# A change to a kernel

A Trainium2 kernel in Tile. Each change is traced through the code before it is run; then its result is given, and at the end why.

## The inputs

From the reference program:

~~~python
kernel_name = 'mk_conv_seq_d4_conv_nhwc64_59bde8'
~~~

The reference program's inputs, by name, type and shape:

~~~text
x: float32 [4, 64, 64, 64]
L0_conv_Wq: float32 [64, 64]
L0_conv_bq: float32 [64]
L0_conv_Wk: float32 [64, 64]
L0_conv_bk: float32 [64]
L0_conv_Wv: float32 [64, 64]
L0_conv_bv: float32 [64]
L0_conv_gamma: float32 [1]
L1_conv_w_theta: float32 [64, 8]
L1_conv_w_phi: float32 [64, 8]
L1_conv_w_g: float32 [64, 32]
L1_conv_w_o: float32 [32, 64]
L1_conv_b_o: float32 [64]
L1_conv_u_theta: float32 [8]
L1_conv_u_phi: float32 [8]
L1_conv_u_g: float32 [32]
L1_conv_u_o: float32 [64]
L1_conv_sigma: float32 []
L2_conv_gn_w: float32 [64]
L2_conv_gn_b: float32 [64]
L2_conv_Wq: float32 [64, 64]
L2_conv_bq: float32 [64]
L2_conv_Wk: float32 [64, 64]
L2_conv_bk: float32 [64]
L2_conv_Wv: float32 [64, 64]
L2_conv_bv: float32 [64]
L2_conv_Wp: float32 [64, 64]
L2_conv_bp: float32 [64]
L3_conv_gamma: float32 [64]
L3_conv_beta: float32 [64]
L3_conv_wq: float32 [64, 64]
L3_conv_bq: float32 [64]
L3_conv_wk: float32 [64, 64]
L3_conv_bk: float32 [64]
L3_conv_wv: float32 [64, 64]
L3_conv_bv: float32 [64]
L3_conv_wp: float32 [64, 64]
L3_conv_bp: float32 [64]
~~~

## The kernel

This version passes the check below. Parts that the changes do not touch are left out, as marked.

~~~python
from contextlib import ExitStack
import concourse.bass as bass
import concourse.tile as tile
from concourse import mybir
from concourse.bass import ds
from concourse.masks import make_identity
FP = mybir.dt.float32
I32 = mybir.dt.int32
AF = mybir.ActivationFunctionType
ALU = mybir.AluOpType
AX = mybir.AxisListType
PSUM = bass.MemoryType.PSUM
SUM_MIN, SUM_MAX = 1e-25, 1e30
def general_path(tc: tile.TileContext, a: dict, out: bass.AP):
    ctx = ExitStack()
    with ctx:
        nc = tc.nc
        x = a["x"]
        B, H, W, C = x.shape
        N = H * W
        P = 128
        NB = N // P
        CH = 1024
        NCH = N // CH
        const = ctx.enter_context(tc.tile_pool(name="const", bufs=1))
        small = ctx.enter_context(tc.tile_pool(name="small", bufs=4))
        xin_p = ctx.enter_context(tc.tile_pool(name="xin", bufs=2))
        xa_p = ctx.enter_context(tc.tile_pool(name="xa", bufs=2))
        qk_p = ctx.enter_context(tc.tile_pool(name="qk", bufs=1))
        v_p = ctx.enter_context(tc.tile_pool(name="v", bufs=2))
        p_p = ctx.enter_context(tc.tile_pool(name="p", bufs=9))
        pt_p = ctx.enter_context(tc.tile_pool(name="pt", bufs=3))
        o_p = ctx.enter_context(tc.tile_pool(name="o", bufs=2))
        ps_s = ctx.enter_context(tc.tile_pool(name="ps_s", bufs=2, space=PSUM))
        ps_t = ctx.enter_context(tc.tile_pool(name="ps_t", bufs=2, space=PSUM))
        ps_o = ctx.enter_context(tc.tile_pool(name="ps_o", bufs=2, space=PSUM))
        def s_tile():
            return ps_s.tile([P, CH], FP, tag="s", name="s")
        def t_tile():
            return ps_t.tile([P, 512], FP, tag="t", name="t")
        def o_tile():
            return ps_o.tile([P, 512], FP, tag="o", name="o")
        def load_x(b):
            t = xin_p.tile([P, NB, C], FP, tag="xin", name="xin")
            half = NB // 2
            src = x[b].rearrange("h w c -> (h w) c").rearrange("(t p) c -> p t c", p=P)
            nc.sync.dma_start(t[:, :half, :], src[:, :half, :])
            nc.sync.dma_start(t[:, half:, :], src[:, half:, :])
            return t
        xin = load_x(0)
        def ctile(shape, name):
            return const.tile(shape, FP, tag=name, name=name)
        def column(dst, src):
            nc.scalar.dma_start(dst, src.rearrange("(c o) -> c o", o=1))
        def rows(dst, src):
            nc.scalar.dma_start(dst, src.partition_broadcast(dst.shape[0]))
        ident = ctile([P, P], "ident")
        make_identity(nc, ident)
        ones = ctile([C, C], "ones")
        nc.gpsimd.memset(ones, 1.0)
        avg2 = ctile([C, C], "avg2")
        nc.gpsimd.memset(avg2, 1.0 / (2 * N))
        avg3 = ctile([C, 8, C // 8], "avg3")
        nc.gpsimd.memset(avg3, 1.0 / (C // 8 * N))
        for base, mult in ((0, 1), (C // 8 - 1, -1)):
            nc.gpsimd.affine_select(
                out=avg3, in_=avg3, compare_op=ALU.is_ge, fill=0.0, base=base,
                pattern=[[-mult * (C // 8), 8], [0, C // 8]], channel_multiplier=mult,
            )
        avg3 = avg3.rearrange("p g j -> p (g j)")
        def twice(name, src):
            t = ctile([C, 2, C], name)
            for i in range(2):
                nc.scalar.dma_start(t[:, i, :], src)
            return t.rearrange("p i f -> p (i f)")
        def column_twice(name, src):
            t = ctile([P, 1], name)
            for i in range(2):
                column(t[i * C : (i + 1) * C, :], src)
            return t
        wq0, wk0 = twice("wq0", a["L0_conv_Wq"]), twice("wk0", a["L0_conv_Wk"])
        bq0, bk0 = column_twice("bq0", a["L0_conv_bq"]), column_twice("bk0", a["L0_conv_bk"])
# ... lines 83 to 132 left out
            def col(name):
                return ctile([r, 1], f"{name}_{n}")
            def inverse_norm(dst, squares):
                nc.scalar.activation(dst, squares, AF.Sqrt)
                nc.vector.tensor_scalar(dst, dst, 1e-12, None, ALU.add)
                nc.vector.reciprocal(dst, dst)
# ... lines 139 to 162 left out
        wth1, wpg1 = ctile([C, 64], "wth1"), ctile([C, 96], "wpg1")
        nc.gpsimd.memset(wth1, 0.0)
        nc.gpsimd.memset(wpg1, 0.0)
        wo1 = ctile([D2 + 1, C], "wo1")
        nc.scalar.dma_start(wo1[D2 : D2 + 1, :], a["L1_conv_b_o"].rearrange("(o c) -> o c", o=1))
# ... lines 168 to 171 left out
        def scores(dst, q, blk, k, c, kk, step):
            for i in range(2):
                r = slice(i * step, i * step + kk)
                nc.tensor.matmul(
                    dst[:, ds(i * 512, 512)],
                    q[r, ds(blk * P, P)],
                    k[r, ds(c * CH + i * 512, 512)],
                    start=True, stop=True,
                )
        def project(dst, w, rhs, m, evacuate):
            for c in range(NCH):
                s = s_tile()
                for i in range(2):
                    nc.tensor.matmul(
                        s[:m, ds(i * 512, 512)], w, rhs[:, ds(c * CH + i * 512, 512)],
                        start=True, stop=True,
                    )
                evacuate(c, dst, s)
        def biased(bias):
            def evacuate(c, dst, s):
                if c % 2 == 0:
                    nc.vector.tensor_scalar(dst[:, ds(c * CH, CH)], s, bias, None, ALU.add)
                else:
                    nc.scalar.activation(dst[:, ds(c * CH, CH)], s, AF.Identity, bias=bias)
            return evacuate
        def values(v, w, bias, rhs):
            for g in range(NB // 8):
                t = t_tile().rearrange("p (i f) -> p i f", f=C)
                for i in range(8):
                    nc.tensor.matmul(t[:, i, :], rhs[:, ds((g * 8 + i) * P, P)], w, start=True, stop=True)
                nc.vector.tensor_tensor(
                    v[:, g * 8 : g * 8 + 8, 0:C], t, bias.unsqueeze(1).to_broadcast([P, 8, C]), ALU.add
                )
        def attention(q, k, v, kk, step, nch, d, group, finish):
            units = NB * nch
            st = {}
            nms, os, on = {}, {}, {}
            late = {}
            def stage_s(u):
                blk, c = divmod(u, nch)
                if c == 0:
                    nms[blk] = small.tile([P, nch], FP, tag=f"nm{nch}", name="nm")
                s = s_tile()
                scores(s, q, blk, k, c, kk, step)
                return s
            def stage_exp(u, s):
                blk, c = divmod(u, nch)
                nm = nms[blk]
                nc.vector.tensor_reduce(nm[:, c : c + 1], s, AX.X, ALU.max, negate=True)
                p = p_p.tile([P, CH], FP, tag="p", name="p")
                nc.scalar.activation(p, s, AF.Exp, bias=nm[:, c : c + 1])
                return p
            def stage_t(u, p):
                pt = pt_p.tile([P, 8, P], FP, tag="pt", name="pt")
                for h in range(2):
                    t = t_tile().rearrange("p (i f) -> p i f", f=P)
                    for i in range(4):
                        nc.tensor.transpose(t[:, i, :], p[:, ds((4 * h + i) * P, P)], ident)
                    if h == 0:
                        nc.vector.tensor_copy(pt[:, 0:4, :], t)
                    else:
                        nc.scalar.copy(pt[:, 4:8, :], t)
                return pt
            def stage_av(u, pt):
                blk, c = divmod(u, nch)
                if c == 0:
                    os[blk] = o_tile()
# ... lines 239 to 243 left out
                if c == nch - 1:
                    combine(blk, o)
                    g, i = divmod(blk, group)
                    if i == group - 1:
                        late.setdefault(u + 4, []).append(g)
            def combine(blk, o):
                nm = nms.pop(blk)
                del os[blk]
                g, i = divmod(blk, group)
                if i == 0:
                    on[g] = o_p.tile([P, group, d], FP, tag=f"on{d}", name="on")
                if nch == 1:
                    total = o[:, 0, :]
                else:
                    least = small.tile([P, 1], FP, tag="least", name="least")
                    nc.vector.tensor_reduce(least, nm, AX.X, ALU.min)
                    wgt = small.tile([P, nch], FP, tag="wgt", name="wgt")
                    nc.scalar.activation(wgt, nm, AF.Exp, bias=least, scale=-1.0)
                    ow = small.tile([P, nch, d], FP, tag="ow", name="ow")
                    nc.vector.tensor_tensor(
                        ow, o, wgt.unsqueeze(2).to_broadcast([P, nch, d]), ALU.mult
                    )
                    total = small.tile([P, d], FP, tag="total", name="total")
                    nc.vector.tensor_reduce(total, ow.rearrange("p c f -> p f c"), AX.X, ALU.add)
                rz = small.tile([P, 1], FP, tag="rz", name="rz")
                nc.vector.reciprocal(rz, total[:, d - 1 : d])
                nc.vector.tensor_scalar(on[g][:, i, :], total, rz, None, ALU.mult)
            for u in range(units + 6):
                if u < units:
                    s = stage_s(u)
                if 0 <= u - 1 < units:
                    st["pt", u - 1] = stage_t(u - 1, st.pop(("p", u - 1)))
                if u < units:
                    st["p", u] = stage_exp(u, s)
                if 0 <= u - 2 < units:
                    stage_av(u - 2, st.pop(("pt", u - 2)))
                for g in late.pop(u - 2, ()):
                    finish(g, on.pop(g))
            assert not late and not on
        def transposed(o, d, name):
            t = t_tile()
            for i in range(4):
                nc.tensor.transpose(t[:d, ds(i * P, P)], o[:, i, :], ident)
            oT = o_p.tile([d, 512], FP, tag=name, name=name)
            nc.scalar.copy(oT, t[:d, :])
            return oT
        def big(name):
            return qk_p.tile([P, N], FP, tag=name, name=name)
        def xa(name):
            return xa_p.tile([C, N], FP, tag="xa", name=name)
        def layer0(xin):
            xT = xa("x0")
            for g in range(NB // 4):
                t = t_tile()
                for i in range(4):
                    nc.tensor.transpose(t[:C, ds(i * P, P)], xin[:, g * 4 + i, :], ident)
                (nc.vector.tensor_copy if g % 2 else nc.scalar.copy)(xT[:, ds(g * 512, 512)], t[:C, :])
            q, k = big("q"), big("k")
            project(q, wq0, xT, P, biased(bq0))
            project(k, wk0, xT, P, biased(bk0))
            v = v_p.tile([P, NB, C + 1], FP, tag="v", name="v0")
            values(v, wv0, bv0, xT)
            acc = [o_tile(), o_tile(), t_tile(), t_tile()]
            LAG = 6
            ps, vs, nms, zs = {}, {}, {}, {}
            for u in range(NB * NCH + LAG):
                if u < NB * NCH:
                    i, c = divmod(u, NCH)
                    if c == 0:
                        nms[i] = small.tile([P, NCH], FP, tag="nm0", name="nm0")
                        zs[i] = small.tile([P, NCH], FP, tag="z0", name="z0")
# ... lines 315 to 318 left out
                    p = ps[u] = p_p.tile([P, CH], FP, tag="p", name="p")
                    nc.scalar.activation(p, s, AF.Exp, bias=nm[:, c : c + 1], accum_out=z[:, c : c + 1])
                    if c == NCH - 1:
                        least = small.tile([P, 1], FP, tag="least", name="least")
                        nc.vector.tensor_reduce(least, nm, AX.X, ALU.min)
                        wgt = small.tile([P, NCH], FP, tag="wgt", name="wgt")
                        nc.scalar.activation(wgt, nm, AF.Exp, bias=least, scale=-1.0)
                        nc.vector.tensor_tensor(z, z, wgt, ALU.mult)
                        rz = small.tile([P, 1], FP, tag="rz", name="rz")
                        nc.vector.tensor_reduce(rz, z, AX.X, ALU.add)
                        nc.vector.reciprocal(rz, rz)
                        nc.vector.tensor_scalar(wgt, wgt, rz, None, ALU.mult)
                        vs[i] = o_p.tile([P, NCH, C], FP, tag="vs", name="vs")
                        nc.gpsimd.tensor_tensor(
                            vs[i],
                            v[:, i, 0:C].unsqueeze(1).to_broadcast([P, NCH, C]),
                            wgt.unsqueeze(2).to_broadcast([P, NCH, C]),
                            ALU.mult,
                        )
                        del nms[i], zs[i]
                if u >= LAG:
                    i, c = divmod(u - LAG, NCH)
                    p = ps.pop(u - LAG)
                    for h in range(2):
                        nc.tensor.matmul(
                            acc[c][h * C : (h + 1) * C, :], vs[i][:, c, :], p[:, ds(h * 512, 512)],
                            start=(i == 0), stop=(i == NB - 1),
                        )
            x1 = xa("x1")
            for c in range(NCH):
                for h in range(2):
                    cols = ds(c * CH + h * 512, 512)
                    nc.vector.scalar_tensor_tensor(
                        x1[:, cols], acc[c][h * C : (h + 1) * C, :], gamma0, xT[:, cols], ALU.mult, ALU.add
                    )
            return x1
        def layer1(x1):
            q, k = big("q"), big("k")
            def plain(c, dst, s):
                (nc.vector.tensor_copy if c % 2 else nc.scalar.copy)(dst[:64, ds(c * CH, CH)], s[:64, :])
            def pooled(c, dst, s):
                nc.vector.tensor_reduce(
                    dst[:96, ds(c * (CH // 4), CH // 4)].rearrange("p (a b) -> p a b", b=W // 2),
                    s[:96, :].rearrange("p (a i b j) -> p a b i j", i=2, b=W // 2, j=2),
                    AX.XY, ALU.max,
                )
            project(q, wth1, x1, 64, plain)
            project(k, wpg1, x1, 96, pooled)
            M = N // 4
            g = v_p.tile([P, M // P, D2 + 1], FP, tag="g", name="g1")
            nc.gpsimd.memset(g[:, :, D2 : D2 + 1], 1.0)
            t = t_tile().rearrange("p (i f) -> p i f", f=D2)
            for i in range(M // P):
# ... lines 372 to 374 left out
            def finish(i, o):
                oT = transposed(o, D2 + 1, "oT1")
                cols = ds(i * 512, 512)
                t = t_tile()
                nc.tensor.matmul(t[:C, :], wo1, oT, start=True, stop=True)
                nc.vector.scalar_tensor_tensor(
                    x2[:, cols], t[:C, :], sigma1, x1[:, cols], ALU.mult, ALU.add
                )
            attention(q, k, g, D8, 32, 1, D2 + 1, 4, finish)
            return x2
        def inverse_deviation(dst, var, eps):
            nc.vector.tensor_scalar(dst, var, eps, None, ALU.add)
            nc.scalar.activation(dst, dst, AF.Sqrt)
            nc.vector.reciprocal(dst, dst)
        def layer2(x2):
            G = C // 2
            xc, sq = big("q"), big("k")
            grouped = lambda ap: ap.rearrange("p (g r) -> p g r", g=G)
            stat = small.tile([C, G], FP, tag="stat2", name="stat2")
            mean = small.tile([C, G], FP, tag="mean2", name="mean2")
# ... lines 395 to 398 left out
            nc.vector.tensor_tensor(
                grouped(xc[:C, :]), grouped(x2),
                mean.unsqueeze(2).to_broadcast([C, G, N // G]), ALU.subtract,
            )
            nc.scalar.activation(sq[:C, :], xc[:C, :], AF.Square)
            stat = small.tile([C, G], FP, tag="stat2", name="stat2")
# ... lines 405 to 407 left out
            rstd = small.tile([C, G], FP, tag="rstd2", name="rstd2")
            inverse_deviation(rstd, t[:C, :G], 1e-5)
            fac = small.tile([C, C], FP, tag="fac2", name="fac2")
            nc.vector.tensor_tensor(
                fac.rearrange("p (g j) -> p g j", j=2), gw2.rearrange("p (g j) -> p g j", j=2),
                rstd.unsqueeze(2).to_broadcast([C, G, 2]), ALU.mult,
            )
            xn = xa("xn2").rearrange("p (h c) -> p h c", c=H)
            xnc = xn.rearrange("p h c -> p c h")
            nc.vector.tensor_tensor(
                xnc, xc[:C, :].rearrange("p (c h) -> p c h", h=W),
                fac.unsqueeze(2).to_broadcast([C, H, W]), ALU.mult,
            )
            nc.vector.tensor_tensor(xn, xn, gb2.unsqueeze(1).to_broadcast([C, W, H]), ALU.add)
            q, k = big("q"), big("k")
            v = v_p.tile([P, NB, H + 1], FP, tag="v", name="v2")
            nc.gpsimd.memset(v[:, :, H : H + 1], 1.0)
            for g in range(W // 4):
                t = t_tile().rearrange("p (h i f) -> p h i f", h=4, i=2)
# ... lines 427 to 432 left out
                for i, dst in enumerate((q, k)):
                    nc.vector.tensor_tensor(
                        dst[:, ds(g * 4 * C, 4 * C)].rearrange("p (h f) -> p h f", f=C), t[:, :, i, :],
                        bqk2[:, i, :].unsqueeze(1).to_broadcast([P, 4, C]), ALU.add,
                    )
            xe = xn.rearrange("p (t r) c -> p r t c", r=2)
            for g in range(NB // 8):
                t = t_tile()
                for r in range(2):
                    nc.tensor.matmul(
                        t[r * C : (r + 1) * C, :], wv2, xe[:, r, 8 * g : 8 * g + 8, :], start=True, stop=True
                    )
                nc.scalar.activation(
                    v[:, 8 * g : 8 * g + 8, 0:H], t.rearrange("p (t c) -> p t c", c=H), AF.Identity, bias=bv2
                )
            x3 = xa("x3")
            view = lambda ap: ap.rearrange("p (c t r) -> p r t c", c=H, r=2)
            x2v, x3v = view(x2), view(x3)
            def finish(g, o):
                for r in range(2):
                    t = t_tile()
                    rr = slice(r * C, (r + 1) * C)
                    nc.tensor.matmul(t[:C, :], wp2[rr, :], o[rr, :, 0:H], start=True, stop=True)
                    nc.vector.scalar_tensor_tensor(
                        x3v[:, r, 8 * g : 8 * g + 8, :], t[:C, :].rearrange("p (t c) -> p t c", c=H), bp2,
                        x2v[:, r, 8 * g : 8 * g + 8, :], ALU.add, ALU.add,
                    )
            attention(q, k, v, H, H, NCH, H + 1, 8, finish)
            return x3
        def layer3(x3, dst):
            h, sq = xa("h3"), big("k")
            stat = small.tile([C, 1], FP, tag="stat3", name="stat3")
            nc.vector.tensor_reduce(stat, x3, AX.X, ALU.add)
            t = t_tile()
            nc.tensor.matmul(t[:C, 0:1], avg3, stat, start=True, stop=True)
            mean = small.tile([C, 1], FP, tag="mean3", name="mean3")
            nc.vector.tensor_copy(mean, t[:C, 0:1])
            nc.vector.tensor_scalar(h, x3, mean, None, ALU.subtract)
            stat = small.tile([C, 1], FP, tag="stat3", name="stat3")
            nc.scalar.activation(sq[:C, :], h, AF.Square, accum_out=stat)
            t = t_tile()
            nc.tensor.matmul(t[:C, 0:1], avg3, stat, start=True, stop=True)
            fac = small.tile([C, 1], FP, tag="fac3", name="fac3")
            inverse_deviation(fac, t[:C, 0:1], 1e-3)
            nc.vector.tensor_tensor(fac, fac, g3, ALU.mult)
            nc.vector.tensor_scalar(h, h, fac, b3, ALU.mult, ALU.add)
            q, k = big("q"), big("k")
            project(q, wq3, h, P, biased(bq3))
            project(k, wk3, h, P, biased(bk3))
            v = v_p.tile([P, NB, C + 1], FP, tag="v", name="v3")
            nc.gpsimd.memset(v[:, :, C : C + 1], 1.0)
            values(v, wv3, bv3, h)
            def finish(g, o):
                oT = transposed(o, C + 1, "oT3")
                t = t_tile().rearrange("p (i f) -> p i f", f=C)
                for i in range(4):
                    nc.tensor.matmul(t[:, i, :], oT[:, ds(i * P, P)], wp3, start=True, stop=False)
                    nc.tensor.matmul(
                        t[:, i, :], h[:, ds((g * 4 + i) * P, P)], ident[:C, :C], start=False, stop=True
                    )
                y = o_p.tile([P, 4, C], FP, tag="y", name="y")
                nc.vector.tensor_copy(y, t[:, 0:4, :])
                nc.sync.dma_start(dst[:, g * 4 : g * 4 + 4, :], y)
            attention(q, k, v, C, C, NCH, C + 1, 4, finish)
        nc.vector.tensor_scalar(wq3, wq3, 0.125, None, ALU.mult)
        nc.vector.tensor_scalar(bq3, bq3, 0.125, None, ALU.mult)
        for b in range(B):
            here = xin
            if b + 1 < B:
                xin = load_x(b + 1)
            dst = out[b].rearrange("h w c -> (h w) c").rearrange("(t p) c -> p t c", p=P)
            layer3(layer2(layer1(layer0(here))), dst)
def fast_path(tc: tile.TileContext, a: dict, out: bass.AP, bad):
    nc = tc.nc
    x = a["x"]
    B, H, W, C = x.shape
    N = H * W
    P = 128
    W2 = W // 2
    S = N // 2
    NC = S // 512
    NB = N // P
    D8, D2 = C // 8, C // 2
    ctx = ExitStack()
    pool = lambda name, bufs, **kw: ctx.enter_context(tc.tile_pool(name=name, bufs=bufs, **kw))
    const, small = pool("const", 1), pool("small", 4)
    xin_p, xa_p, qk_p, v_p = pool("xin", 2), pool("xa", 3), pool("qk", 1), pool("v", 2)
    p_p, z_p, o_p = pool("p", 10), pool("z", 2), pool("o", 2)
    ps_s, ps_a = pool("ps_s", 2, space=PSUM), pool("ps_a", 4, space=PSUM)
    def s_tile():
        return ps_s.tile([P, 1024], FP, tag="s", name="s")
    def a_tile(name):
        return ps_a.tile([P, 512], FP, tag="a", name=name)
    def tokens(ap):
        return ap.rearrange("(k r) (i w) c -> r w k i c", r=4, i=2)
    def load_x(b):
        t = xin_p.tile([P, NB // 2, 2, C], FP, tag="xin", name="xin")
        src = tokens(x[b])
        for r in range(4):
            for i in range(2):
                nc.sync.dma_start(t[r * W2 : (r + 1) * W2, :, i, :], src[r, :, :, i, :])
        return t
    def ctile(shape, name):
        return const.tile(shape, FP, tag=name, name=name)
    load = nc.scalar.dma_start
    def column(name, src, reps=2):
        t = ctile([P, 1], name)
        n = P // reps
        for i in range(reps):
            load(t[i * n : (i + 1) * n, :], src.rearrange("(c o) -> c o", o=1))
        return t
    def rows(dst, src):
        load(dst, src.partition_broadcast(dst.shape[0]))
    def diagonal(name, src):
        t = ctile([P, P], name)
        nc.gpsimd.memset(t, 0.0)
        for i in range(2):
            load(t[i * C : (i + 1) * C, i * C : (i + 1) * C], src)
        return t
    def fourfold(name, src):
        t = ctile([P, P], name)
        for i in range(2):
            for j in range(2):
                load(t[i * C : (i + 1) * C, j * C : (j + 1) * C], src)
        return t
    xin = load_x(0)
    ident = ctile([P, P], "ident")
    make_identity(nc, ident)
    ones = ctile([P, P], "ones")
    nc.gpsimd.memset(ones, 1.0)
    ok = ctile([P, 512], "ok")
    nc.gpsimd.memset(ok, 1.0)
    wq0, wk0, wv0 = fourfold("wq0", a["L0_conv_Wq"]), diagonal("wk0", a["L0_conv_Wk"]), diagonal("wv0", a["L0_conv_Wv"])
    bq0, bk0 = column("bq0", a["L0_conv_bq"]), column("bk0", a["L0_conv_bk"])
    bv0 = ctile([P, C], "bv0")
    rows(bv0, a["L0_conv_bv"])
    gamma0 = ctile([P, 1], "gamma0")
    rows(gamma0, a["L0_conv_gamma"])
    avg2 = ctile([P, P], "avg2")
    nc.gpsimd.memset(avg2, 1.0 / (2 * N))
    avg16 = ctile([P, 16, D8], "avg16")
    nc.gpsimd.memset(avg16, 1.0 / (D8 * N))
    for base, mult in ((0, 1), (D8 - 1, -1)):
        nc.gpsimd.affine_select(
            out=avg16, in_=avg16, compare_op=ALU.is_ge, fill=0.0, base=base,
            pattern=[[-mult * D8, 16], [0, D8]], channel_multiplier=mult,
        )
    avg3 = ctile([P, 2, 8, D8], "avg3")
    for i in range(2):
        nc.gpsimd.tensor_tensor(avg3[:, i, :, :], avg16[:, 0:8, :], avg16[:, 8:16, :], ALU.add)
    avg3 = avg3.rearrange("p i g j -> p (i g j)")
    sigma1 = ctile([P, 1], "sigma1")
    rows(sigma1, a["L1_conv_sigma"])
    bo1 = column("bo1", a["L1_conv_b_o"])
    nc.vector.tensor_tensor(bo1, bo1, sigma1, ALU.mult)
    gw2, gb2 = ctile([P, C], "gw2"), ctile([P, C], "gb2")
    rows(gw2, a["L2_conv_gn_w"])
    rows(gb2, a["L2_conv_gn_b"])
    bq2, bk2 = ctile([P, C], "bq2"), ctile([P, C], "bk2")
    rows(bq2, a["L2_conv_bq"])
    rows(bk2, a["L2_conv_bk"])
    nc.vector.tensor_scalar(bq2, bq2, 0.125, None, ALU.mult)
    bv2, bp2 = column("bv2", a["L2_conv_bv"]), column("bp2", a["L2_conv_bp"])
    wq3, wk3, wv3 = diagonal("wq3", a["L3_conv_wq"]), fourfold("wk3", a["L3_conv_wk"]), diagonal("wv3", a["L3_conv_wv"])
    wp3 = diagonal("wp3", a["L3_conv_wp"])
    bq3, bk3, bp3 = column("bq3", a["L3_conv_bq"]), column("bk3", a["L3_conv_bk"]), column("bp3", a["L3_conv_bp"])
    bv3 = ctile([P, C], "bv3")
    rows(bv3, a["L3_conv_bv"])
    g3, b3 = column("g3", a["L3_conv_gamma"]), column("b3", a["L3_conv_beta"])
# ... lines 602 to 622 left out
        def col(name):
            return ctile([P, 1], f"{name}_{n}")
        def inverse_norm(dst, squares):
            nc.scalar.activation(dst, squares, AF.Sqrt)
            nc.vector.tensor_scalar(dst, dst, 1e-12, None, ALU.add)
            nc.vector.reciprocal(dst, dst)
# ... lines 629 to 651 left out
        for dst, part, cols in dsts:
# ... lines 653 to 655 left out
    for t in (wth1, wpg1, *wo1):
        nc.gpsimd.memset(t, 0.0)
    every = slice(0, P)
    half = lambda i: slice(i * C, (i + 1) * C)
    quarter = lambda q: slice(q * 32, q * 32 + 32)
    spectral("theta", [(wth1[half(q % 2), q * 32 : q * 32 + D8], half(q % 2), slice(0, D8)) for q in range(4)])
    spectral("phi", [(wpg1[:, q * 32 : q * 32 + D8], every, slice(0, D8)) for q in range(4)])
    spectral("g", [(wpg1[:, q * 32 + D8 : q * 32 + 2 * D8], every, slice(q * D8, q * D8 + D8)) for q in range(4)])
    spectral(
        "o",
        [(wo1[q // 2][quarter(q), half(q % 2)], quarter(q), slice(0, C)) for q in range(4)],
        factor=sigma1,
    )
    def evacuate(i, dst, src, bias=None):
        if i % 2:
            if bias is None:
                nc.vector.tensor_copy(dst, src)
            else:
                nc.vector.tensor_scalar(dst, src, bias, None, ALU.add)
        elif bias is None:
            nc.scalar.copy(dst, src)
        else:
            nc.scalar.activation(dst, src, AF.Identity, bias=bias)
    def chunk(c):
        return ds(c * 512, 512)
    def project_stacked(dst, w, rhs, bias, odd):
        for j in range(NC // 2):
            s = s_tile()
            for i in range(2):
                nc.tensor.matmul(s[:, chunk(i)], w, rhs[:, chunk(2 * j + i)], start=True, stop=True)
            evacuate(j + odd, dst[:, ds(j * 1024, 1024)], s, bias)
    def project_twice(dst, w, rhs, bias, odd):
        for c in range(NC):
            s = s_tile()
            for i in range(2):
                nc.tensor.matmul(s[:, chunk(i)], w[half(i), :], rhs[half(i), chunk(c)], start=True, stop=True)
            evacuate(c + odd, dst[:, :, chunk(c)], s.rearrange("p (i f) -> p i f", i=2), bias)
    def values(v, w, rhs, bias):
        for g in range(2):
            s = s_tile()
            for k in range(8):
                nc.tensor.matmul(s[:, ds(k * P, P)], rhs[:, ds((g * 8 + k) * P, P)], w, start=True, stop=True)
            nc.vector.tensor_tensor(
                v[:, g * 16 : g * 16 + 16, :], s.rearrange("p (k f) -> p k f", f=C),
                bias.unsqueeze(1).to_broadcast([P, 16, C]), ALU.add,
            )
    def in_range(r, width):
        o, t = ok[:, 0:width], o_p.tile([P, 512], FP, tag="holds", name="holds")[:, 0:width]
        for bound, holds in ((1.0 / SUM_MAX, ALU.is_ge), (1.0 / SUM_MIN, ALU.is_le)):
            nc.gpsimd.tensor_scalar(t, r, bound, None, holds)
            nc.gpsimd.tensor_tensor(o, o, t, ALU.mult)
    def xa(name):
        return xa_p.tile([P, S], FP, tag="xa", name=name)
    def twofold(name):
        return qk_p.tile([P, 2, S], FP, tag=name, name=name)
    def pipeline(n, lag, first, then, hooks):
        for u in range(0, n + lag, 2):
            for i in (u, u + 1):
                if i < n:
                    first(i)
            for i in (u - lag, u - lag + 1):
                if 0 <= i < n:
                    then(i)
                    for f in hooks.pop(i, ()):
                        f()
        for u in sorted(hooks):
            for f in hooks[u]:
                f()
    def layer0(xin):
        xT = xa("x0")
        for g in range(NC):
            t = a_tile("t")
            for i in range(4):
                nc.tensor.transpose(t[:, ds(i * P, P)], xin[:, g * 4 + i, :, :].rearrange("p i c -> p (i c)"), ident)
            evacuate(g, xT[:, chunk(g)], t)
        q, k = twofold("q"), qk_p.tile([P, S], FP, tag="ks", name="k")
        project_twice(q, wq0, xT, bq0, 0)
        project_stacked(k, wk0, xT, bk0, 0)
        v = v_p.tile([P, NB, C], FP, tag="v", name="v")
        values(v, wv0, xT, bv0)
        acc = [a_tile("acc") for _ in range(NC)]
        rz = z_p.tile([P, NB], FP, tag="rz", name="rz")
        ps, vs, zs = {}, {}, {}
        def first(u):
            m, c = divmod(u, NC)
            if c == 0:
                zs[m] = small.tile([P, NC], FP, tag="z0", name="z0")
            s = s_tile()
            for i in range(2):
                nc.tensor.matmul(
                    s[:, chunk(i)], q[half(i), m % 2, ds(m // 2 * P, P)], k[half(i), chunk(c)],
                    start=True, stop=True,
                )
            p = ps[u] = p_p.tile([P, 1024], FP, tag="p", name="p")
            nc.scalar.activation(p, s, AF.Exp, accum_out=zs[m][:, c : c + 1])
            if c == NC - 1:
                z = small.tile([P, 1], FP, tag="zsum", name="zsum")
                nc.vector.tensor_reduce(z, zs.pop(m), AX.X, ALU.add)
                nc.vector.reciprocal(rz[:, m : m + 1], z)
                vs[m] = o_p.tile([P, C], FP, tag="vs", name="vs")
                nc.vector.tensor_scalar(vs[m], v[:, m, :], rz[:, m : m + 1], None, ALU.mult)
        def then(u):
            m, c = divmod(u, NC)
            p = ps.pop(u)
            for i in range(2):
                nc.tensor.matmul(
                    acc[c][half(i), :], vs[m], p[:, chunk(i)], start=(m == 0), stop=(m == NB - 1)
                )
        pipeline(NB * NC, 6, first, then, {})
        in_range(rz, NB)
        x1 = xa("x1")
        for c in range(NC):
            nc.vector.scalar_tensor_tensor(x1[:, chunk(c)], acc[c], gamma0, xT[:, chunk(c)], ALU.mult, ALU.add)
        return x1
    def layer1(x1):
        th = qk_p.tile([P, S], FP, tag="ks", name="th")
        project_stacked(th, wth1, x1, None, 0)
        M = N // 4
        pg = qk_p.tile([P, M], FP, tag="pg", name="pg")
        for c in range(NC):
            s = s_tile()
            for i in range(2):
                nc.tensor.matmul(s[:, chunk(i)], wpg1[half(i), :], x1[half(i), chunk(c)], start=True, stop=True)
            nc.vector.tensor_reduce(
                pg[:, ds(c * 256, 256)].rearrange("p (a b) -> p a b", b=16),
                s.rearrange("p (a i b j) -> p a b i j", i=2, b=16, j=2), AX.XY, ALU.max,
            )
        g = v_p.tile([P, M // P, 4, D8], FP, tag="g", name="g")
        s = s_tile()
        for k in range(M // P):
            nc.tensor.transpose(s[:, ds(k * P, P)], pg[:, ds(k * P, P)], ident)
        nc.vector.tensor_copy(g, s.rearrange("p (k q f) -> p k q f", q=4, f=32)[:, :, :, D8 : 2 * D8])
        x2 = xa("x2")
        NK = M // P
        ps, accs, zaccs = {}, {}, {}
        def first(u):
            j, k = divmod(u // 2, NK)
            e = u % 2
            s = s_tile()
            for i in range(2):
                r = slice((2 * e + i) * 32, (2 * e + i) * 32 + D8)
                nc.tensor.matmul(s[:, chunk(i)], pg[r, ds(k * P, P)], th[r, chunk(2 * j + e)], start=True, stop=True)
            p = ps[u] = p_p.tile([P, 1024], FP, tag="p", name="p")
            nc.scalar.activation(p, s, AF.Exp)
            if k == 0:
                if e == 0:
                    zaccs[j] = z_p.tile([P, 2, 1024], FP, tag="zacc", name="zacc")
                nc.vector.tensor_copy(zaccs[j][:, e, :], p)
            else:
                nc.vector.tensor_tensor(zaccs[j][:, e, :], zaccs[j][:, e, :], p, ALU.add)
        def then(u):
            j, k = divmod(u // 2, NK)
            e = u % 2
            if k == 0 and e == 0:
                accs[j] = a_tile("acc")
            p = ps.pop(u)
            for i in range(2):
                nc.tensor.matmul(
                    accs[j][quarter(2 * e + i), :], g[:, k, :, :].rearrange("p q f -> p (q f)"), p[:, chunk(i)],
                    start=(k == 0), stop=(k == NK - 1),
                )
        def finish(j):
            z = a_tile("zt")
            for q in range(4):
                nc.tensor.matmul(
                    z[quarter(q), :], ones[:, 0:32], zaccs[j][:, q // 2, chunk(q % 2)], start=True, stop=True
                )
            r = o_p.tile([P, 512], FP, tag="r", name="r")
            nc.vector.reciprocal(r, z)
            in_range(r, 512)
            o = o_p.tile([P, 512], FP, tag="o", name="o")
            nc.vector.tensor_tensor(o, accs.pop(j), r, ALU.mult)
            for e in range(2):
                t = a_tile("t")
                nc.tensor.matmul(t, wo1[e], o, start=True, stop=True)
                c = chunk(2 * j + e)
                nc.vector.scalar_tensor_tensor(x2[:, c], t, bo1, x1[:, c], ALU.add, ALU.add)
        pipeline(4 * NK, 2, first, then, {2 * NK - 1 + 4: [lambda: finish(0)], 4 * NK: [lambda: finish(1)]})
        return x2
    def attention(q, k, v, finish):
        ps, accs, zaccs = {}, {}, {}
        def first(u):
            c, j = divmod(u, NB)
            s = s_tile()
            for i in range(2):
                for e in range(2):
                    nc.tensor.matmul(
                        s[half(e), chunk(i)], k[half(i), j % 2, ds(j // 2 * P + e * C, C)], q(i, c),
                        start=True, stop=True,
                    )
            p = ps[u] = p_p.tile([P, 1024], FP, tag="p", name="p")
            nc.scalar.activation(p, s, AF.Exp)
            if j == 0:
                zaccs[c] = z_p.tile([P, 1024], FP, tag="zacc", name="zacc")
                nc.vector.tensor_copy(zaccs[c], p)
            else:
                nc.vector.tensor_tensor(zaccs[c], zaccs[c], p, ALU.add)
        def then(u):
            c, j = divmod(u, NB)
            if j == 0:
                accs[c] = [a_tile("acc") for _ in range(2)]
            p = ps.pop(u)
            for e in range(2):
                for i in range(2):
                    nc.tensor.matmul(
                        accs[c][e][half(i), :], v[half(e), j, :], p[half(e), chunk(i)],
                        start=(j == 0), stop=(j == NB - 1),
                    )
        def normalise(c):
            z = s_tile()[:, 0:512]
            for i in range(2):
                nc.tensor.matmul(z[half(i), :], ones[:, 0:C], zaccs[c][:, chunk(i)], start=True, stop=True)
            r = o_p.tile([P, 512], FP, tag="r", name="r")
            nc.vector.reciprocal(r, z)
            in_range(r, 512)
            o = o_p.tile([P, 512], FP, tag="o", name="o")
            acc = accs.pop(c)
            nc.scalar.copy(o, acc[0])
            nc.vector.tensor_tensor(o, o, acc[1], ALU.add)
            nc.vector.tensor_tensor(o, o, r, ALU.mult)
            hold[c] = o
        hold = {}
        hooks = {}
        for c in range(NC):
            end = c * NB + NB - 1
            hooks.setdefault(end + 2, []).append(lambda c=c: normalise(c))
            for d, f in enumerate(finish):
                hooks.setdefault(end + 4 + 2 * d, []).append(lambda c=c, f=f: f(c, hold))
        pipeline(NC * NB, 2, first, then, hooks)
    def inverse_deviation(dst, var, eps):
        nc.vector.tensor_scalar(dst, var, eps, None, ALU.add)
        nc.scalar.activation(dst, dst, AF.Sqrt)
        nc.vector.reciprocal(dst, dst)
    def layer2(x2):
        G = H // 2
        xc, sq = xa("xc"), qk_p.tile([P, S], FP, tag="ks", name="sq")
        grouped = lambda ap: ap.rearrange("p (g r) -> p g r", g=G)
        small_tile = lambda name: small.tile([P, G], FP, tag=name, name=name)
# ... lines 894 to 898 left out
        nc.vector.tensor_tensor(
            grouped(xc), grouped(x2), mean.unsqueeze(2).to_broadcast([P, G, S // G]), ALU.subtract
        )
        nc.scalar.activation(sq, xc, AF.Square)
# ... lines 903 to 908 left out
        fac = small.tile([P, G, 2], FP, tag="fac2", name="fac2")
        nc.vector.tensor_tensor(
            fac, gw2.rearrange("p (g j) -> p g j", j=2), rstd.unsqueeze(2).to_broadcast([P, G, 2]), ALU.mult
        )
        xn = xa("xn").rearrange("p (w h) -> p w h", h=H)
        nc.vector.tensor_tensor(
            xn.rearrange("p w h -> p h w"), xc.rearrange("p (h w) -> p h w", w=W2),
            fac.rearrange("p g j -> p (g j)").unsqueeze(2).to_broadcast([P, H, W2]), ALU.mult,
        )
        nc.vector.tensor_tensor(xn, xn, gb2.unsqueeze(1).to_broadcast([P, W2, H]), ALU.add)
        q, k = twofold("q"), twofold("k")
        for g in range(W2 // 4):
            s = s_tile().rearrange("p (i w j f) -> p i w j f", i=2, w=4, j=2)
            for w in range(4):
                for i in range(2):
                    for d in range(2):
                        nc.tensor.matmul(
                            s[half(d), i, w, :, :].rearrange("p j f -> p (j f)"),
                            xn[half(i), 4 * g + w, :], wqk2[half(i), :], start=True, stop=True,
                        )
            for j, (dst, bias) in enumerate(((q, bq2), (k, bk2))):
                for i in range(2):
                    nc.vector.tensor_tensor(
                        dst[:, i, ds(g * 256, 256)].rearrange("p (w f) -> p w f", f=C), s[:, i, :, j, :],
                        bias.unsqueeze(1).to_broadcast([P, 4, C]), ALU.add,
                    )
        v = v_p.tile([P, NB // 2, 2, H], FP, tag="v", name="v")
        xe = xn.rearrange("p (t e) h -> p e t h", e=2)
        for g in range(2):
            s = s_tile()
            for i in range(2):
                for e in range(2):
                    nc.tensor.matmul(
                        s[half(e), chunk(i)], wv2[half(i), :], xe[half(i), e, 8 * g : 8 * g + 8, :],
                        start=True, stop=True,
                    )
# ... lines 945 to 951 left out
        def turn(c, hold):
            o = hold.pop(c)
            t = a_tile("t")
            for i in range(4):
                nc.tensor.transpose(t[:, ds(i * P, P)], o[:, ds(i * P, P)], ident)
            hold[c] = oT = o_p.tile([P, 4, 2, H], FP, tag="oT", name="oT")
            nc.scalar.copy(oT, t.rearrange("p (t i h) -> p t i h", t=4, i=2))
        def last(c, hold):
            oT = hold.pop(c)
            for e in range(2):
                t = a_tile("t")
                for i in range(2):
                    nc.tensor.matmul(t[half(i), 0:256], wp2[half(e), :], oT[half(e), :, i, :], start=True, stop=True)
                nc.vector.scalar_tensor_tensor(
                    x3v[:, e, 4 * c : 4 * c + 4, :], t[:, 0:256].rearrange("p (t h) -> p t h", h=H), bp2,
                    x2v[:, e, 4 * c : 4 * c + 4, :], ALU.add, ALU.add,
                )
        attention(
            lambda i, c: q[half(i), i, chunk(c)], k, v.rearrange("p t i h -> p (t i) h"), [turn, last]
        )
        return x3
    def layer3(x3, dst):
        h, sq = xa("h3"), qk_p.tile([P, S], FP, tag="ks", name="sq")
        col = lambda name: small.tile([P, 1], FP, tag=name, name=name)
# ... lines 976 to 989 left out
        q, k = qk_p.tile([P, S], FP, tag="ks", name="q"), twofold("k")
        project_stacked(q, wq3, h, bq3, 0)
        project_twice(k, wk3, h, bk3, 0)
        v = v_p.tile([P, NB, C], FP, tag="v", name="v")
        values(v, wv3, h, bv3)
        def project(c, hold):
            o = hold.pop(c)
            t = a_tile("t")
            nc.tensor.matmul(t, wp3, o, start=True, stop=True)
            hold[c] = y = o_p.tile([P, 512], FP, tag="y", name="y")
            nc.vector.scalar_tensor_tensor(y, t, bp3, h[:, chunk(c)], ALU.add, ALU.add)
        def store(c, hold):
            y = hold.pop(c)
            t = a_tile("t")
            for i in range(4):
                nc.tensor.transpose(t[:, ds(i * P, P)], y[:, ds(i * P, P)], ident)
            yT = o_p.tile([P, 4, 2, C], FP, tag="yT", name="yT")
            nc.scalar.copy(yT, t.rearrange("p (k i c) -> p k i c", k=4, i=2))
            for r in range(4):
                for i in range(2):
                    nc.sync.dma_start(
                        dst[r, :, 4 * c : 4 * c + 4, i, :], yT[r * W2 : (r + 1) * W2, :, i, :]
                    )
        attention(lambda i, c: q[half(i), chunk(c)], k, v, [project, store])
    for b in range(B):
        here = xin
# ... lines 1016 to 1018 left out
    least = small.tile([P, 1], FP, tag="least", name="least")
# ... lines 1020 to 1025 left out
def conv_seq_kernel(tc: tile.TileContext, a: dict, out: bass.AP):
    nc = tc.nc
    with tc.tile_pool(name="flag", bufs=1) as flag:
        bad = flag.tile([1, 1], I32, name="bad")
        fast_path(tc, a, out, bad)
        n_bad = nc.values_load(bad[0:1, 0:1], min_val=0, max_val=128, skip_runtime_bounds_check_because="it is a count of 128 partitions")
        with tc.If(n_bad > 0):
            general_path(tc, a, out)
_INS = [
# ... lines 1035 to 1042 left out
def kernel(**inputs):
    import numpy as _np
    import concourse.bacc as _bacc
    import concourse.tile as _tile
    from concourse import mybir as _mybir
    from concourse.bass_utils import run_bass_kernel_spmd as _run
    nc = _bacc.Bacc("TRN2", target_bir_lowering=False, num_devices=1)
    arrays, args = {}, {}
    for name in _INS:
# ... lines 1052 to 1055 left out
        args[name] = nc.dram_tensor(
# ... lines 1057 to 1059 left out
    out = nc.dram_tensor("out_0_dram", shape, FP, kind="ExternalOutput").ap()
# ... lines 1061 to 1065 left out
~~~

## The check

Each version is built for the chip and then run in the instruction-level simulator with its race detector on. The run must end, and the outputs must be finite and agree with the reference within bounds. A version can fail by a data race, a semaphore race, a deadlock, NaN or inf, wrong values, a read of memory that it has not written, or a refusal by the build. The simulator fills memory that was never written with NaN and refuses most reads of bytes that still belong to an earlier tile. Tile gives a tile its slot at its first write; tiles of one tag take their slots in the order in which the code first writes them, while other ready work may be reordered; a deadlock over slots is found when the kernel is built. The race detector takes semaphore waits and drains, with what follows from them, as order. Queue order serves between TensorE's matmuls and transposes, except in the row-tile case below; on another engine it does not order a compute instruction's write after an earlier compute instruction's read, whatever the distance. It also counts as data races, when nothing orders them, two engines on one PSUM bank and 32-partition quadrant, reads included; two matmuls from different row tiles of one tiling mode into one bank and quadrant; and two Pool instructions in which different Q7 cores both read or both write the same 16 partitions, the cores being counted from each operand's start partition. A wait on an engine's compute instruction covers its earlier compute instructions. Most reads of SBUF or PSUM bytes last written under another tensor's name are refused, padding included.

## Change 1, to the kernel above

~~~diff
--- before.py
+++ after.py
@@ -518,6 +518,7 @@
     const, small = pool("const", 1), pool("small", 4)
     xin_p, xa_p, qk_p, v_p = pool("xin", 2), pool("xa", 3), pool("qk", 1), pool("v", 2)
     p_p, z_p, o_p = pool("p", 10), pool("z", 2), pool("o", 2)
+    vs_p = pool("vs", 1)
     ps_s, ps_a = pool("ps_s", 2, space=PSUM), pool("ps_a", 4, space=PSUM)
     def s_tile():
         return ps_s.tile([P, 1024], FP, tag="s", name="s")
@@ -742,26 +743,47 @@
                 zs[m] = small.tile([P, NC], FP, tag="z0", name="z0")
             s = s_tile()
             for i in range(2):
-                nc.tensor.matmul(
-                    s[:, chunk(i)], q[half(i), m % 2, ds(m // 2 * P, P)], k[half(i), chunk(c)],
-                    start=True, stop=True,
-                )
+                for e in range(2):
+                    nc.tensor.matmul(
+                        s[half(e), chunk(i)], q[half(i), m % 2, ds(m // 2 * P + e * C, C)], k[half(i), chunk(c)],
+                        start=True, stop=True,
+                    )
             p = ps[u] = p_p.tile([P, 1024], FP, tag="p", name="p")
             nc.scalar.activation(p, s, AF.Exp, accum_out=zs[m][:, c : c + 1])
             if c == NC - 1:
                 z = small.tile([P, 1], FP, tag="zsum", name="zsum")
                 nc.vector.tensor_reduce(z, zs.pop(m), AX.X, ALU.add)
                 nc.vector.reciprocal(rz[:, m : m + 1], z)
-                vs[m] = o_p.tile([P, C], FP, tag="vs", name="vs")
-                nc.vector.tensor_scalar(vs[m], v[:, m, :], rz[:, m : m + 1], None, ALU.mult)
-        def then(u):
-            m, c = divmod(u, NC)
-            p = ps.pop(u)
-            for i in range(2):
-                nc.tensor.matmul(
-                    acc[c][half(i), :], vs[m], p[:, chunk(i)], start=(m == 0), stop=(m == NB - 1)
+        pairs = NB * NC // 2
+        def scale(t, e, dst):
+            if 0 <= t < pairs:
+                m = 2 * t // NC
+                nc.gpsimd.tensor_tensor(
+                    dst[half(e), :], v[half(e), m, :], rz[half(e), m : m + 1].to_broadcast([C, C]), ALU.mult
                 )
-        pipeline(NB * NC, 6, first, then, {})
+        def add(t, e, vs):
+            if 0 <= t < pairs:
+                m = 2 * t // NC
+                for c in (2 * t % NC, 2 * t % NC + 1):
+                    p = ps[2 * t + c % 2]
+                    for i in range(2):
+                        nc.tensor.matmul(
+                            acc[c][half(i), :], vs[half(e), :], p[half(e), chunk(i)],
+                            start=(m == 0 and e == 0), stop=(m == NB - 1 and e == 1),
+                        )
+                        yield
+        for t in range(pairs + 4):
+            if t >= 3:
+                vs = vs_p.tile([P, C], FP, tag="vs", name="vs")
+                scale(t - 3, 0, vs)
+                scale(t - 4, 1, vs)
+            if t < pairs:
+                first(2 * t)
+                first(2 * t + 1)
+            if t >= 3:
+                lower, upper = add(t - 3, 0, vs), add(t - 4, 1, vs)
+                for row_tile in (lower, upper) * 4:
+                    next(row_tile, None)
         in_range(rz, NB)
         x1 = xa("x1")
         for c in range(NC):
~~~

### Trace

1. The diff, hunk by hunk.
- Hunk 1 adds the SBUF pool `vs_p` with one slot, tag "vs", tile [128, 64] fp32, 256 bytes per partition.
- Hunk 2a splits each score matmul into two, with outputs `s[half(e), chunk(i)]` and 64 stationary columns of `q`.
- Hunk 2b removes the VectorE scaling of `vs[m]` from `first`, removes `then` and the `pipeline` call.
- Hunk 2c adds `scale`, a GpSimd `tensor_tensor` on one partition half of `vs`, reading `v` and `rz`.
- Hunk 2d adds the generator `add`, with 64-row matmuls into `acc[c][half(i), :]` and new `start`/`stop` flags.
- Hunk 2e adds the loop over `t`, which alternates `lower` and `upper` on TensorE.

2. Constants. `xa` is [128, S], `fourfold` fills 2·C = 128, so C = 64. `values` writes 32 blocks, so NB = 32, N = 4096, S = 2048, NC = 4 and `pairs` = 64. `acc` is four tiles of [128, 512] fp32, one bank each. `s` is two banks, two slots. The sum 4 + 4 = 8 banks is unchanged.

3. Hunk 2a. Do the four matmuls cover `s` and keep row tiles apart? For m = 5: `q[half(i), 1, ds(256 + e*64, 64)]` gives output partitions e·64 to e·64+63, the same tokens on the same partitions as before. The row tile is `half(i)` and the bank is `chunk(i)`, so rows 0–63 write the first bank and rows 64–127 the second. The two values of e write quadrants 0–1 and 2–3, so neither `start=True` clears bits that the other needs. All of `s` is written before the Exp.

4. Who writes `rz[:, m]` before `scale` reads it? It is written in `first(4m+3)`, on trip t = 2m+1. At the top of trip t, `scale(t-3, 0)` reads column m = 2(t-3)//4.
- t = 3: m = 0, written on trip 1.
- t = 5: m = 1, written on trip 3.
- t = 65: pair 62, m = 31, written on trip 63.
The upper call lags one pair more. Every column is written two trips or more ahead, and Tile adds the VectorE-to-Pool wait.

5. Are both halves of `vs` written when read? On t = 3 only the lower half is written, and `add(-1, 1, vs)` is empty, so only the lower half is read. On t = 67 `scale(64, 0)` is skipped and so is `add(64, 0)`; the upper half serves pair 63. On the trips between, each half is written for the same pair that reads it. No unwritten byte of `vs` is read.

6. Pool operands. `vs`, `v` and `rz` are in SBUF, which GpSimd can reach. The second call starts at partition 64 on all three operands. With cores counted from each operand's start partition, core 0 handles partitions 0–15 in the first call and 64–79 in the second. The two calls of one trip touch disjoint partitions. Across trips the same half is handled by the same core numbers for `v`, `rz` and `vs`, so no 16 partitions pass to a different core. The later `in_range(rz, NB)` reads `rz` from partition 0, where core 4 reads partitions 64–79 that core 0 read in `scale`. That is a read-read pair on Pool at the end of the layer, possibly unordered, and met only after the whole loop.

7. Slots of tag "p", ten in number. On trip t the tiles still to be read are pairs t-4 to t-1, eight tiles, and `first` adds two: ten. Tile p(2t) needs the slot of pair t-5, whose last reader, `upper`, was issued on trip t-1. The count fits exactly. The single `vs` slot is released by the matmuls of trip t-1, which wait on nothing from trip t. No cycle forms.

8. Accumulation flags. `lower` on t = 3 has m = 0, e = 0, c = 0, 1 with `start=True`; on t = 4 it starts c = 2, 3. `upper` for pair 0 comes on t = 4, after the start of banks 0 and 1, and for pair 1 on t = 5. Each `start` covers its own two quadrants through `half(i)`. `stop` falls on `upper` for pairs 62 and 63, the last writes. In issue order the sums are complete: lower and upper tokens of every m are added once.

9. Row tiles against banks within a trip. `lower` uses rows 0–63, `upper` rows 64–127, both with K = 64 and M = 64, so one tiling mode.
- t = 4: L writes acc[2], acc[2], acc[3], acc[3]; U writes acc[0], acc[0], acc[1], acc[1].
- t = 5: L writes acc[0], acc[1]; U writes acc[2], acc[3].
Pairs t-3 and t-4 differ in parity, so inside one trip the two row tiles always use different banks.

10. Row tiles against banks across trips. On t = 3 row tile 0 writes `acc[0][half(0)]`, and on t = 4 row tile 64 writes the same bank and quadrants. The Trainium skill, PSUM — Partial Sum Buffer, states that different row tiles may not access one bank at the same time and that software must synchronise them. Under Tile two TensorE writes get queue order only, which the check does not accept across row tiles. Is there a semaphore chain between them?

11. The candidate chain runs through `vs`. With `pool("vs", 1)` the tile of trip t takes the only slot, and its release depends on all accessors of the tile of trip t-1, among them all eight matmuls of L and U on that trip. The first write, `scale(t-3, 0, vs)`, therefore waits on the TensorE semaphore for those matmuls. `scale(t-4, 1, vs)` writes the same new tile, so it depends on the same release, or follows the waiting instruction on Pool. The first U matmul of trip t reads `vs[half(1), :]` and waits on Pool for the second `scale`; a wait on an engine's compute instruction covers its earlier compute instructions, so it covers the first `scale` and its wait as well. The first L matmul waits on the first `scale`. Both chains are semaphore waits: L(t-1) before U(t), and U(t-1) before L(t). The single slot closes the conflict.

12. Back to the `in_range` pair of step 6. Its first instruction, `tensor_scalar(t, r, bound, None, holds)`, reads `rz` and writes a new "holds" tile. Its wait for `rz` is on VectorE's last `reciprocal`, on trip 63. That precedes the `scale` calls of trips 64 to 67, so it does not cover them. The "holds" slot was last used by Pool instructions of an earlier batch, or is fresh on batch 0. Nothing printed makes it wait on the last `scale`, and Tile tracks RAW, WAR and WAW, not read against read. `scale(63, 1)` reads `rz[64:128, 31]` with cores 0–3, and `in_range` reads `rz[:, 0:32]` with cores 4–7 on those partitions. This matches the counted race: two Pool instructions in which different cores both read the same 16 partitions.

13. The lines that call `layer0` in the batch loop are left out; the finding does not rest on them.

14. Weighing. Shapes, slots, flags and values hold, and the PSUM row-tile conflict is closed by `vs_p = pool("vs", 1)`. What stays open is the Pool read-read pair on `rz[64:128]`, between the upper `scale` calls and `in_range(rz, NB)`, present on every schedule unless the builder orders such pairs itself. The forecast is a data race reported at the end of layer 0 of the first batch.

Verdict before the run: it fails with a data race (chance of passing: 42 in 100).

### Result

The version passed the check. It also gave the right result on a Trainium2 chip.

## Why change 1 passed

A near version failed with a data race:

~~~text
PsumBankConflict: PSUM bank conflict (core 0): PE WRITE(acc_459) and the earlier PE WRITE(acc_459) both use PSUM bank 7, partitions 0-31, and nothing orders them: the earlier instruction is PE instruction #89 and engine PE is only synchronized with PE instructions through #88. PSUM collision: two Tensor Engine matmuls from different row tiles (stationary operands at SBUF partitions 0 and 64, tiling mode 64x64) write the same PSUM bank quadrant (partitions 0-63 and 0-63) without ordering. The PE array runs different row tiles of one tiling mode concurrently; on trn2 this is NRT error 1004 (PSUM_COLLISION) at 4 or more fp32 columns per matmul and silently wrong sums at 1-2 columns.
[cut]
~~~

From that version to this one (the hunks that bear on the fault; one other is left out):

~~~diff
--- before.py
+++ after.py
@@ -519,5 +518,6 @@
     const, small = pool("const", 1), pool("small", 4)
     xin_p, xa_p, qk_p, v_p = pool("xin", 2), pool("xa", 3), pool("qk", 1), pool("v", 2)
-    p_p, z_p, o_p, vs_p = pool("p", 10), pool("z", 2), pool("o", 2), pool("vs", 4)
+    p_p, z_p, o_p = pool("p", 10), pool("z", 2), pool("o", 2)
+    vs_p = pool("vs", 1)
     ps_s, ps_a = pool("ps_s", 2, space=PSUM), pool("ps_a", 4, space=PSUM)
     def s_tile():
@@ -755,25 +755,34 @@
                 nc.vector.tensor_reduce(z, zs.pop(m), AX.X, ALU.add)
                 nc.vector.reciprocal(rz[:, m : m + 1], z)
-                vs[m] = vs_p.tile([P, C], FP, tag="vs", name="vs")
-                nc.vector.tensor_scalar(vs[m], v[:, m, :], rz[:, m : m + 1], None, ALU.mult)
-        def add(t, e):
-            m = 2 * t // NC
-            for c in (2 * t % NC, 2 * t % NC + 1):
-                p = ps[2 * t + c % 2]
-                for i in range(2):
-                    nc.tensor.matmul(
-                        acc[c][half(i), :], vs[m][half(e), :], p[half(e), chunk(i)],
-                        start=(m == 0 and e == 0), stop=(m == NB - 1 and e == 1),
-                    )
-                    yield
         pairs = NB * NC // 2
+        def scale(t, e, dst):
+            if 0 <= t < pairs:
+                m = 2 * t // NC
+                nc.gpsimd.tensor_tensor(
+                    dst[half(e), :], v[half(e), m, :], rz[half(e), m : m + 1].to_broadcast([C, C]), ALU.mult
+                )
+        def add(t, e, vs):
+            if 0 <= t < pairs:
+                m = 2 * t // NC
+                for c in (2 * t % NC, 2 * t % NC + 1):
+                    p = ps[2 * t + c % 2]
+                    for i in range(2):
+                        nc.tensor.matmul(
+                            acc[c][half(i), :], vs[half(e), :], p[half(e), chunk(i)],
+                            start=(m == 0 and e == 0), stop=(m == NB - 1 and e == 1),
+                        )
+                        yield
         for t in range(pairs + 4):
+            if t >= 3:
+                vs = vs_p.tile([P, C], FP, tag="vs", name="vs")
+                scale(t - 3, 0, vs)
+                scale(t - 4, 1, vs)
             if t < pairs:
                 first(2 * t)
                 first(2 * t + 1)
-            lower = add(t - 3, 0) if 0 <= t - 3 < pairs else ()
-            upper = add(t - 4, 1) if 0 <= t - 4 < pairs else ()
-            for _ in zip_longest(lower, upper):
-                pass
+            if t >= 3:
+                lower, upper = add(t - 3, 0, vs), add(t - 4, 1, vs)
+                for row_tile in (lower, upper) * 4:
+                    next(row_tile, None)
         in_range(rz, NB)
         x1 = xa("x1")
~~~

The weak place is `acc[c][half(i), :]`. `lower` writes it from stationary rows 0–63 on trip t−1, and `upper` writes the same bank and quadrants from rows 64–127 on trip t. The Trainium skill, PSUM — Partial Sum Buffer, states that different row tiles must not access one bank at once and that software must synchronise them. The message agrees.

`vs_p = pool("vs", 1)`, with a new `vs` tile on every trip, supplies that order. The `scale` writes of trip t need the only slot, so they wait for all `add` matmuls of trip t−1. The `add` matmuls of trip t read `vs` and wait for `scale`. Within a trip, pairs t−3 and t−4 differ in parity, so one row tile uses `acc[0]`, `acc[1]` and the other `acc[2]`, `acc[3]`.

The near version had `pool("vs", 4)` and wrote `vs[m]` once per m, trips ahead of its use. Nothing made `upper` wait for the previous `lower`. Its message names `acc_459`, bank 7, stationary operands at partitions 0 and 64, partitions 0-63. That fits the two row tiles on neighbouring trips, such as `lower` of trip 3 against `upper` of trip 4; the message does not name the trips.

The Pool pair on `rz` that the trace named is in this version and raised nothing. What orders it is not printed; likely a wait that Tile adds.

The trace in hindsight. Step 11 found the line that closes the real risk. Step 12 went wrong: "Nothing printed makes it wait on the last `scale`, and Tile tracks RAW, WAR and WAW, not read against read." It assumed without checking that those three are all Tile orders. Tile also serialises any pair of two engines on one PSUM bank within a tensor, and the exception named for it is TensorE writes across row tiles. The printed code holds no semaphore and no `tile_critical`, so a missing printed wait proved nothing.

The Trainium skill, GPSIMD Engine Reference, warns of a read after another core's write; here VectorE writes `rz` and Pool only reads it. Step 14 called the pair "present on every schedule unless the builder orders such pairs itself", which rests the verdict on unknown builder behaviour. It was a residual risk, not enough to turn the forecast to a failure.

Step 11's "all eight matmuls" is four on trips 3 and 67.

To carry over. When a change under Tile lets two row tiles accumulate into one PSUM bank and quadrant, look for a chain of waits through another engine between them, such as a one-slot pool rewritten on every trip. Do not forecast a race between two Pool reads only because no wait is printed, since Tile writes the waits.
